# A change to a kernel

A Trainium2 kernel in raw Bass. Each change is traced through the code before it is run; then its result is given, and at the end why.

## The inputs

The reference program's inputs, by name, type and shape:

~~~text
x: float32 [3125, 256]
src: int32 [50000]
dst: int32 [50000]
edge_attr_64: float32 [50000, 64]
edge_weight: float32 [50000]
L0_gnn_W: float32 [256, 256]
L0_gnn_att_src: float32 [8, 32]
L0_gnn_att_dst: float32 [8, 32]
L0_gnn_bias: float32 [256]
L0_gnn_ln_w: float32 [256]
L0_gnn_ln_b: float32 [256]
L0_ffn_router_w: float32 [8, 256]
L0_ffn_w1: float32 [8, 256, 256]
L0_ffn_b1: float32 [8, 256]
L0_ffn_w2: float32 [8, 256, 256]
L0_ffn_b2: float32 [8, 256]
L1_gnn_W1: float32 [256, 576]
L1_gnn_b1: float32 [256]
L1_gnn_W2: float32 [256, 256]
L1_gnn_b2: float32 [256]
L1_gnn_W_ih: float32 [768, 256]
L1_gnn_b_ih: float32 [768]
L1_gnn_W_hh: float32 [768, 256]
L1_gnn_b_hh: float32 [768]
L1_ffn_router_w: float32 [32, 256]
L1_ffn_router_b: float32 [32]
L1_ffn_W1: float32 [32, 256, 64]
L1_ffn_b1: float32 [32, 64]
L1_ffn_W2: float32 [32, 64, 256]
L1_ffn_b2: float32 [32, 256]
L2_gnn_weight: float32 [256, 256]
L2_gnn_bias: float32 [256]
L2_ffn_Wr: float32 [256, 8]
L2_ffn_br: float32 [8]
L2_ffn_W1: float32 [8, 256, 256]
L2_ffn_b1: float32 [8, 256]
L2_ffn_g1: float32 [8, 256]
L2_ffn_be1: float32 [8, 256]
L2_ffn_m1: float32 [8, 256]
L2_ffn_v1: float32 [8, 256]
L2_ffn_W2: float32 [8, 256, 256]
L2_ffn_b2: float32 [8, 256]
L2_ffn_g2: float32 [8, 256]
L2_ffn_be2: float32 [8, 256]
L2_ffn_m2: float32 [8, 256]
L2_ffn_v2: float32 [8, 256]
L2_ffn_Wo: float32 [8, 256, 256]
L2_ffn_bo: float32 [8, 256]
L3_gnn_c1_w1: float32 [256, 256]
L3_gnn_c1_b1: float32 [256]
L3_gnn_c1_w2: float32 [256, 256]
L3_gnn_c1_b2: float32 [256]
L3_gnn_c1_g: float32 [256]
L3_gnn_c1_b: float32 [256]
L3_gnn_bn1_g: float32 [256]
L3_gnn_bn1_b: float32 [256]
L3_gnn_c2_w1: float32 [256, 256]
L3_gnn_c2_b1: float32 [256]
L3_gnn_c2_w2: float32 [256, 256]
L3_gnn_c2_b2: float32 [256]
L3_gnn_c2_g: float32 [256]
L3_gnn_c2_b: float32 [256]
L3_gnn_bn2_g: float32 [256]
L3_gnn_bn2_b: float32 [256]
L3_ffn_gate_w: float32 [256, 16]
L3_ffn_gate_b: float32 [16]
L3_ffn_w1: float32 [16, 256, 512]
L3_ffn_b1: float32 [16, 512]
L3_ffn_w2: float32 [16, 512, 256]
L3_ffn_b2: float32 [16, 256]
L3_ffn_gamma: float32 [256]
L3_ffn_beta: float32 [256]
~~~

## The kernel

This version passes the check below. Parts that the changes do not touch are left out, as marked.

~~~python
# ... lines 1 to 3 stand in the diff
F32 = mybir.dt.float32
I32 = mybir.dt.int32
BF16 = mybir.dt.bfloat16
ALU = mybir.AluOpType
ACT = mybir.ActivationFunctionType
AX = mybir.AxisListType.X
N, D, E = 3125, 256, 50000
P = 125
NB = N // P
K = D // 128
EC = E // P
NT = (E + NB * 127) // 128 + 1
NT += -NT % 32
SLOTS = NT * 128
G = 8
GROUPS = NT // G
U = 4
HEADS, HC = 8, 32
ED = 64
CH = 4
# ... lines 24 to 27 left out
XG = D + 8
def chunk_blocks(c):
    return range(CH * c, min(CH * c + CH, NB))
class Chain:
    def __init__(self, eng, sem, base=0):
        self.eng, self.sem, self.base, self.n = eng, sem, base, 0
        self.meanwhile = None
    def step(self, ins):
        ins.then_inc(self.sem, 1)
        self.n += 1
    def sync(self):
        self.eng.wait_ge(self.sem, self.base + self.n)
    def link(self, ins):
        self.step(ins)
        if self.meanwhile:
            self.meanwhile()
        self.sync()
    def loop(self, i, per):
        body = Chain(self.eng, self.sem, self.base + self.n + i * per)
# ... lines 47 to 59 left out
def phase(nc, name):
    with nc.cleanup_on_exit(), ExitStack() as ctx:
        def sb(what, shape, dt=F32):
            return ctx.enter_context(nc.sbuf_tensor(f"{name}_{what}", shape, dt))
        def sem(what):
            return nc.alloc_semaphore(f"{name}_{what}")
        yield sb, sem
def bc(ap, n):
    return ap.unsqueeze(2).to_broadcast([ap.shape[0], ap.shape[1], n])
def bc_mid(ap, n):
    return ap.unsqueeze(1).to_broadcast([ap.shape[0], n, ap.shape[1]])
def row(ap, n=P):
# ... lines 72 to 80 left out
def place_vectors():
    place, tile, at = {}, 0, 0
    for name, e, f in VECTORS:
        rows = e * f // 128
        if at + rows > 128:
            tile, at = tile + 1, 0
# ... lines 87 to 89 left out
TURNED = [("L1_gnn_W1", 256, 576), ("L0_ffn_router_w", 8, 256)]
# ... lines 91 to 100 left out
AG = 4
AR = 6
ER = 3
def turning(nc, S, A, sb, names):
    natural = {n: sb(n, [128, -(-r // 128), c]) for n, r, c in names}
    turned = {n: sb(n + "_t", [128, -(-c // 128), r]) for n, r, c in names}
    loads, jobs, stores = [], [], []
    for n, r, c in names:
# ... lines 109 to 112 left out
        for a in range(-(-r // 128)):
            for b in range(-(-c // 128)):
                rows, cols = min(128, r - a * 128), min(128, c - b * 128)
# ... lines 116 to 124 left out
class Ranking:
    def __init__(self, S, sb, sem, name, bank, addr, blk):
        self.name, self.bank, self.addr, self.blk = name, bank, addr, blk
        self.key = sb(f"{name}_key", [P, EC])
        self.counted, self.based, self.step = sem(f"{name}_counted"), sem(f"{name}_based"), sem(f"{name}_step")
        self.ge = S.acc[:].rearrange("p t c -> p (t c)").bitcast(BF16)[:, 0:(NB + 1) * EC]\
            .rearrange("p (b e) -> p b e", e=EC)
        self.onehot = S.xn[:].rearrange("p t c -> p (t c)").bitcast(BF16)[:, 0:NB * EC]\
# ... lines 133 to 142 left out
    def dve(self, dve, S, T, meanwhile=None):
        ch = Chain(dve, self.step)
        ge, onehot = self.ge, self.onehot
# ... lines 146 to 195 left out
        self.ch = ch
    def blocks(self, dve, S, T):
        ch = self.ch
# ... lines 199 to 204 left out
    RING = 3
    def __init__(self, S, A, sb, sem):
        self.S, self.A = S, A
        self.addr, self.blk = sb("edge_slot", [P, SC], I32), S.local["src"]
        self.stage, self.pad = sb("edge_stage", [P, self.RING, SG, EW]), sb("edge_pad", [P, EW])
        self.loaded = [sem(f"edge_rows_in{r}") for r in range(self.RING)]
        self.scattered = [sem(f"edge_rows_out{r}") for r in range(self.RING)]
        self.pads_out, self.go = sem("edge_pads_out"), sem("edge_go")
        self.groups, self.columns = 0, 0
# ... lines 214 to 249 left out
def front(nc, S, A, scatter, gat):
    place, ntiles = place_vectors()
    S.column = {name: tile * 128 + at for name, (tile, at, _) in place.items()}
    AGROUPS = EC // AG
    a_src, node, most = gat.a_src, gat.node, gat.most
    with phase(nc, "front") as (sb, sem):
        vec = sb("vec", [128, ntiles, 128])
        turned, loads, jobs, stores = turning(nc, S, A, sb, TURNED)
        vec_zero, consts, pads_set = sem("vec_zero"), sem("consts"), sem("pads_set")
        keys_in, loaded, blocks_turned, blocks_copied, stored = (
            sem(x) for x in ("keys_in", "loaded", "blocks_turned", "blocks_copied", "stored"))
# ... lines 261 to 267 left out
        T = Tables()
        T.one_t, T.ones_p, T.before = sb("one_t", [128, EC]), sb("ones_p", [P, 128]), sb("before", [P, P])
        T.iota_t, T.pad_no = sb("iota_t", [128, NT]), sb("pad_no", [P, PADC])
        T.count, T.total, T.free = sb("count", [P, NB]), sb("total", [128, NB]), sb("free", [128, NB])
        T.tiles_i, T.tiles = sb("tiles_i", [128, NB], I32), sb("tiles", [128, NB])
# ... lines 273 to 276 left out
        src = Ranking(S, sb, sem, "src", 6, scatter.addr, scatter.blk)
# ... lines 278 to 282 left out
        stage = back[0:P, 0:EC, :]
# ... lines 284 to 297 left out
        NW = 5
        work = sb("work", [P, NW, D])
# ... lines 300 to 511 left out
def layer_norm(nc, S, name, turn=True):
# ... lines 513 to 515 left out
        dve_step, var_ready, root_ready = sem("dve_step"), sem("var_ready"), sem("root_ready")
        normed, turned, emptied = sem("blocks_normed"), sem("blocks_turned"), sem("banks_emptied")
# ... lines 518 to 550 left out
def inverse_root(ch, dve, S, src, eps, var, root, inv, var_ready, root_ready, n=1):
# ... lines 552 to 559 left out
class Group:
    def __init__(self, n, slot, turn, least):
        self.n, self.slot, self.turn, self.least = n, slot, turn, least
    def tiles(self):
        return bass.ds(self.n * G, G)
    def next(self):
        return Group(self.n + 1, (self.slot + 1) % U, self.turn + (self.slot + 1) // U, self.least + 1)
    def previous(self):
        return Group(self.n - 1, (self.slot - 1) % U, self.turn + (self.slot - 1) // U, self.least - 1)
    def since(self, back):
        assert isinstance(self.n, int) or self.least >= back
        return self.least >= back
    def tile_since(self, t, back):
        assert isinstance(self.n, int) or self.least * G + t >= back
        return self.least * G + t >= back
def pipeline(eng, *stages, groups=GROUPS):
    def step(i, g):
        for lag, stage in stages:
            n = U * i + (g - lag)
            if not isinstance(i, int):
                stage(Group(n, (g - lag) % U, i + (g - lag) // U, 2 * U + g - lag))
            elif 0 <= n < groups:
                stage(Group(n, n % U, n // U, n))
# ... lines 583 to 590 left out
def gather_groups(pool, ends, table, rows, free, gathered, go, after=None):
# ... lines 592 to 602 left out
def rows_in(q):
    return (q.turn + 1) * 16 * G
def one_hots(dve, S, q, onehot, local, selected):
    dve.tensor_tensor(onehot[:, q.slot % onehot.shape[1]], bc_mid(S.iota[:, 0:P], G), bc(local[:, q.tiles()], P),
                      ALU.is_equal).then_inc(selected, 1)
def even_turn(q):
    return (q.n // 2 + 1) * 16 if isinstance(q.n, int) else (q.turn * (U // 2) + q.slot // 2 + 1) * 16
def accumulate(dve, S, q, ids, width, banks, summed, added, tiles=range(G)):
    for t in tiles:
        b = ids.of(q, t)
        dve.wait_ge(summed, q.n * G + t + 1)
        if q.tile_since(t, 1):
            dve.wait_ge(added, q.n * G + t)
        here = S.acc[:, bass.ds(b, 1), 0:width].rearrange("p a c -> p (a c)")
        dve.tensor_tensor(here, here, S.ps[0:P, t % banks, 0:width], ALU.add).then_inc(added, 1)
def turn(pe, S, q, bank, onehot_b, selected, turned, turned_out, banks=2):
    pe.wait_ge(selected, q.n + 1)
    if q.since(banks):
        pe.wait_ge(turned_out, 2 * (q.n - banks + 1))
    for t in range(G):
        ins = pe.transpose(S.ps[:, bank + q.slot % banks, :].bitcast(BF16)[0:P, t * 128:(t + 1) * 128],
                           onehot_b[:, q.slot % 2, t, :], S.ident_b[:])
    ins.then_inc(turned, 1)
def widen(act, S, q, bank, onehot_b, onehot, onehot_t, turned, turned_out, banks=2):
    act.wait_ge(turned, q.n + 1)
    act.copy(onehot_t[:, q.slot % 2],
             S.ps[:, bank + q.slot % banks, :].bitcast(BF16)[0:P, :].rearrange("p (t e) -> p t e", e=128))\
        .then_inc(turned_out, 1)
    act.copy(onehot[:, q.slot], onehot_b[:, q.slot % 2]).then_inc(turned_out, 1)
class BlockIds:
    def __init__(self, nc, eng, blk):
        self.nc, self.engine, self.blk = nc, eng.engine, blk
    def of(self, q, t):
        if t == 0:
            _, self.values = self.nc.values_load_multi_w_load_instructions(
                self.blk[0:1, q.tiles()], engines=[self.engine], min_val=0, max_val=NB - 1,
                skip_runtime_bounds_check_because="the sort counts the starts of blocks 1 to NB - 1 that lie at or "
                                                  "below the tile, so the id lies in 0 to NB - 1")
        return self.values[t]
# ... lines 642 to 651 left out
def gat(nc, S, A, tables, edges):
    ends, local, blk = S.end["dst"], S.local["dst"], S.blk["dst"]
# ... lines 654 to 656 left out
    with phase(nc, "gat") as (sb, sem):
        dve_step = sem("dve_step")
        ch = Chain(None, dve_step)
        gathered = [sem(f"max_gathered{u}") for u in range(U)]
        go, far_ready, masked, rounded, spread, reduced, merged = (
            sem(f"max_{x}") for x in ("go", "far_ready", "masked", "rounded", "spread", "reduced", "merged"))
        with nc.Block() as block, ExitStack() as ctx:
            def mb(what, shape, dt=F32):
                return ctx.enter_context(nc.sbuf_tensor(f"gat_{what}", shape, dt))
# ... lines 666 to 692 left out
                    def stage(q):
                        dve.wait_ge(spread, q.n * G + t + 1)
                        k = 2 * (t % 4)
                        dve.tensor_reduce(red[:, q.slot, t, :],
                                          S.ps[0:P, k:k + 2, :].rearrange("p k (h e) -> p (k h) e", e=128),
                                          AX, ALU.max).then_inc(reduced, 1)
                    return stage
                def merge(t):
                    def stage(q):
                        b = ids.of(q, t)
                        dve.wait_ge(reduced, q.n * G + t + 1)
                        if q.tile_since(t, 1):
                            dve.wait_ge(merged, q.n * G + t)
                        here = at_block(most, b)
                        dve.tensor_tensor(here, here, red[:, q.slot, t, :], ALU.max).then_inc(merged, 1)
# ... lines 708 to 729 left out
        gathered = [sem(f"gathered{u}") for u in range(U)]
        go, selected, turned, turned_out, looked_up, scoring = (
            sem(x) for x in ("go", "selected", "turned", "turned_out", "looked_up", "scoring"))
        shifted, weighted, scaled, summed, added, self_ready, self_exp, nodes_ready = (
            sem(x) for x in ("shifted", "weighted", "scaled", "summed", "added", "self_ready", "self_exp",
                             "nodes_ready"))
        with nc.Block() as block, ExitStack() as ctx:
            def mb(what, shape, dt=F32):
                return ctx.enter_context(nc.sbuf_tensor(f"gat_{what}2", shape, dt))
# ... lines 739 to 774 left out
                def scale(q):
                    dve.wait_ge(weighted, q.n + 1)
                    v = rows[:, q.slot, :, 0:D].rearrange("e t (h c) -> e t h c", h=HEADS)
                    wt = rows[:, q.slot, :, D:XG].unsqueeze(3).to_broadcast([128, G, HEADS, HC])
                    dve.tensor_tensor(v, v, wt, ALU.mult).then_inc(scaled, 1)
# ... lines 780 to 787 left out
                def weigh(q):
                    act.wait_ge(shifted, q.n + 1)
                    act.activation(rows[:, q.slot, :, D:XG], score[:, q.slot % 2], ACT.Exp).then_inc(weighted, 1)
# ... lines 791 to 796 left out
                def total(q):
                    pe.wait_ge(scaled, q.n + 1)
                    for t in range(G):
                        if q.tile_since(t, 4):
                            pe.wait_ge(added, q.n * G + t - 3)
                        pe.matmul(S.ps[0:P, t % 4, 0:XG], onehot[:, q.slot, t, :], rows[:, q.slot, t, :],
                                  start=True, stop=True).then_inc(summed, 1)
# ... lines 804 to 815 left out
        with nc.Block() as block, ExitStack() as ctx:
            stats = ctx.enter_context(nc.sbuf_tensor("gat_stats", [P, NB, 6], F32))
            mv = ctx.enter_context(nc.sbuf_tensor("gat_mv", [P, NB, 2], F32))
            var, root, inv = (ctx.enter_context(nc.sbuf_tensor(f"gat_{x}", [P, NB], F32)) for x in ("var", "root", "inv"))
# ... lines 820 to 856 left out
def expert_weights(nc, S, A, name, n, rule, weights, bias, comb, comb_t, b2=None, target=None, base=None,
                   picked=None, edges=None):
# ... lines 859 to 864 left out
        col, pair = sb("col", [P, NB]), sb("pair", [P, NB, 2])
        if picked:
            at_f, pair = picked
        dve_step, act_step = sem("dve_step"), sem("act_step")
        loaded, product, exp_ready, exp_done, combined, turned, emptied, biased, added = (
            sem(x) for x in ("loaded", "product", "exp_ready", "exp_done", "combined", "turned", "emptied",
                             "biased", "added"))
# ... lines 872 to 993 left out
        fetched, go, pe_go = sem("constants_fetched"), sem("go"), sem("pe_go")
        loaded = [sem(f"weights_loaded{h}") for h in range(2)]
        done = [sem(f"weights_used{h}") for h in range(2)]
        first, hidden, middle, hidden2, last, added, masks, masked_sem = (
            sem(x) for x in ("first", "hidden", "middle", "hidden2", "last", "added", "masks", "masked"))
# ... lines 999 to 1188 left out
    def __init__(self, function, bias, scale=None):
        self.function, self.tables = function, [bias] + ([scale] if scale else [])
    def apply(self, act, out, in_, mine):
        scale = {"scale": mine[1]} if len(mine) > 1 else {}
# ... lines 1193 to 1212 left out
def mpnn(nc, S, A):
    ends, local, blk = S.end["src"], S.local["src"], S.blk["src"]
    w1t = S.turned["L1_gnn_W1"]
    with phase(nc, "mpnn") as (sb, sem):
        own = sb("own", [P, NB, 3, D], BF16)
        loaded, product, split, out_own, out_other, stored, back_in, taken = (
            sem(x) for x in ("loaded", "product", "split", "out_own", "out_other", "stored", "back_in", "taken"))
        with nc.Block() as block, ExitStack() as ctx:
# ... lines 1221 to 1223 left out
            back = ctx.enter_context(nc.sbuf_tensor("mpnn_back", [128, NT, 2], F32))
# ... lines 1225 to 1273 left out
        gathered = [sem(f"gathered{u}") for u in range(U)]
        edges_in = [sem(f"edges_in{u}") for u in range(2)]
        (go, selected, turned, turned_out, widened, products, messages, joined, rectified, summed, added, ready) = (
            sem(x) for x in ("go", "selected", "turned", "turned_out", "widened", "products", "messages", "joined",
                             "rectified", "summed", "added", "ready"))
        with nc.Block() as block, ExitStack() as ctx:
            def mb(what, shape, dt=F32):
                return ctx.enter_context(nc.sbuf_tensor(f"mpnn_{what}", shape, dt))
# ... lines 1282 to 1305 left out
                def select(q):
                    if q.since(2):
                        dve.wait_ge(widened, q.n - 1)
                    one_hots(dve, S, q, onehot_b, local, selected)
                def message(t):
                    def stage(q):
                        half, m = t // (G // 2), t % (G // 2)
                        if m == 0:
                            dve.wait_ge(edges_in[half], 16 * (q.n + 1))
                        dve.wait_ge(products, q.n * G + t + 1)
                        v = edge[:, half, m, :]
                        dve.tensor_tensor(v, v, S.ps[:, 2 + t % PB, 0:D], ALU.add).then_inc(messages, 1)
                    return stage
                def join(half):
                    def stage(q):
                        if half == 0:
                            dve.wait_ge(gathered[q.slot], rows_in(q))
                        at = slice(half * (G // 2), (half + 1) * (G // 2))
                        dve.wait_ge(messages, q.n * G + at.stop)
                        v = rows[:, q.slot, at, 0:D]
                        dve.tensor_tensor(v, v, edge[:, half], ALU.add).then_inc(joined, 1)
# ... lines 1327 to 1389 left out
def gru(nc, S, A):
    with phase(nc, "gru") as (sb, sem):
# ... lines 1392 to 1397 left out
        (loaded, dve_step, turned, turned_out, aggregated, agg_out, gates, gates_out, sig, cand, tanh) = (
            sem(x) for x in ("loaded", "dve_step", "turned", "turned_out", "aggregated", "agg_out", "gates",
                             "gates_out", "sigmoids", "candidates", "tanhs"))
        with nc.Block() as block:
# ... lines 1402 to 1453 left out
            def _(act):
                for s in range(NB + 4):
                    if s < NB:
# ... lines 1457 to 1461 left out
                        act.copy(degree[:, s % 2, :], S.ps[0:1, s % 2, K * P:(K + 1) * P]).then_inc(turned_out, 1)
# ... lines 1463 to 1506 left out
def ffn1(nc, S, A):
    n = 32
    with phase(nc, "ffn1") as (sb, sem):
# ... lines 1510 to 1512 left out
        with phase(nc, "ffn1m") as (sb2, sem2):
            comb_b = sb2("comb_b", [n, N], BF16)
            sel = sb2("sel", [n, n // 2, 128], BF16)
            steps, zeroed, ready = sem2("steps"), sem2("zeroed"), sem2("ready")
            with nc.Block() as block:
# ... lines 1518 to 1526 left out
                def _(dve):
                    dve.tensor_copy(comb_b[:], comb_t[:]).then_inc(ready, 1)
                    dve.wait_ge(ready, 1)
# ... lines 1530 to 1532 left out
            def last(e):
                v = A["L1_ffn_W2"].rearrange("(q j) h d -> q (j h) d", j=2)
                pick = v[bass.ds(e, 1)] if not isinstance(e, int) else v[e:e + 1]
                return pick.rearrange("a p d -> p a d")
            experts(nc, S, "experts1", n // 2, first, None, last, 128,
                    Layer(ACT.Relu, (S.pcol, S.column["L1_ffn_b1"])), None, comb, S.acc, masked=(sel, comb_b))
            with nc.Block() as block:
                @block.vector
# ... lines 1541 to 1560 stand in the diff
    c.link(tt(s2, s2, rd, ALU.mult))
    c.link(ts(s, s2, 1e-18, None, ALU.max))
    def series():
        c.link(ts(s2m, s2, 0.05, None, ALU.min))
        c.link(ts(r1, s2m, 1.0 / 11, None, ALU.mult))
        c.link(stt(r1, r1, 1.0 / 9, s2m, ALU.add, ALU.mult))
# ... lines 1567 to 1581 left out
    c.link(ts(m, p, -1.0, 1.0, ALU.mult, ALU.add))
    c.link(dve.reciprocal(m, m))
    c.link(stt(p, p, 1.0, m, ALU.add, ALU.mult))
    ask(ACT.Ln, p, p, 1.0, last_of_series)
    c.link(stt(r2, p, 0.5, m, ALU.mult, ALU.mult))
    c.link(tt(r2, r2, r1, ALU.subtract))
# ... lines 1588 to 1596 stand in the diff
    c.link(ts(r1, s2m, 1.0 / 11, None, ALU.mult))
    for k in (9, 7, 5, 3):
        c.link(stt(r1, r1, 1.0 / k, s2m, ALU.add, ALU.mult))
    c.link(ts(r1, r1, 1.0, None, ALU.add))
    c.link(ts(p, s, 1.0 - 2.0 ** -23, None, ALU.min))
    c.link(ts(m, p, -1.0, 1.0, ALU.mult, ALU.add))
    c.link(dve.reciprocal(m, m))
    c.link(stt(p, p, 1.0, m, ALU.add, ALU.mult))
    ask(ACT.Ln, p, p, 1.0)
    c.link(dve.reciprocal(m, s))
    c.link(stt(r2, p, 0.5, m, ALU.mult, ALU.mult))
    c.link(tt(r2, r2, r1, ALU.subtract))
    c.link(ts(m, s2, 0.04, None, ALU.is_gt))
    c.link(tt(r2, r2, m, ALU.mult))
# ... lines 1611 to 1766 stand in the diff
        v, cols = sb("v", [P, NB, D]), sb("cols", [P, 18, NB])
        uT = sb("uT", [128, 2, K, P])
        junk = sb("junk", [P, D])
        tiny = sb("tiny", [P, 12])
        loaded, u_ready, turned, turned_out, product, emptied = (
            sem(x) for x in ("loaded", "u_ready", "turned", "turned_out", "product", "emptied"))
        jobs = []
        with nc.Block() as block:
# ... lines 1775 to 1780 left out
            def _(dve):
                ch = Chain(dve, dve_step)
                tt, ts, stt = dve.tensor_tensor, dve.tensor_scalar, dve.scalar_tensor_tensor
                acc = S.acc[:, :, 0:D]
                x2, V, Y, X, n2, n1, c1, c2, rd, p, m, un, pn, at, g, s2m, r1, r2 = (cols[:, k, :] for k in range(18))
                def ask(func, out, in_, scale):
                    jobs.append((func, out, in_, scale))
                    dve.sem_inc(act_ask, 1)
                    dve.wait_ge(act_done, len(jobs))
                def dots(out, a, b):
                    for t in range(NB):
                        ch.link(dve.tensor_tensor_reduce(junk[:], a[:, t, :], b[:, t, :], 1.0, 0.0, ALU.mult, ALU.add,
                                                         out[:, t:t + 1]))
# ... lines 1794 to 1809 left out
                def combine(out, a, b):
# ... lines 1811 to 1813 left out
                    for t in range(NB):
                        bt = b[:, t, :] if b is not bias else bias[:]
                        ch.step(stt(out[:, t, :], bt, c2[:, t:t + 1], out[:, t, :], ALU.mult, ALU.add))
                    ch.sync()
                def scale(y, by):
# ... lines 1819 to 1831 stand in the diff
                ch.link(tt(g, g, un, ALU.mult))
                ask(ACT.Tanh, g, g, 0.5)
                ch.link(dve.reciprocal(m, un))
                ch.link(tt(g, g, m, ALU.mult))
                scale(acc, g)
                dots(V, S.xn, acc)
# ... lines 1838 to 1886 left out
            def _(act):
                for n, (func, out, in_, scale) in enumerate(jobs[:4]):
                    act.wait_ge(act_ask, n + 1)
                    act.activation(out, in_, func, scale=scale).then_inc(act_done, 1)
# ... lines 1891 to 1896 left out
                for n, (func, out, in_, scale) in enumerate(jobs[4:]):
                    act.wait_ge(act_ask, 4 + n + 1)
                    act.activation(out, in_, func, scale=scale).then_inc(act_done, 1)
# ... lines 1900 to 1920 left out
def ffn2(nc, S, A):
    n = 8
    with phase(nc, "ffn2") as (sb, sem):
# ... lines 1924 to 1927 left out
        with phase(nc, "ffn2a") as (sb2, sem2):
            tmp = sb2("tmp", [128, 2, 3, 2 * n])
            dve_step, ask, done = sem2("dve_step"), sem2("ask"), sem2("done")
            with nc.Block() as block:
# ... lines 1932 to 1937 left out
                def _(dve):
                    ch = Chain(dve, dve_step)
                    for l in range(2):
                        b, g, be, m, var = (S.pcol[:, S.column[f"L2_ffn_{x}{l + 1}"]:S.column[f"L2_ffn_{x}{l + 1}"] + 2 * n]
                                            for x in ("b", "g", "be", "m", "v"))
                        bias, scale = aff[:, l, 0, :], aff[:, l, 1, :]
# ... lines 1944 to 1962 left out
def column_norm(ch, dve, src, stats, mv, sem_ask, sem_done, count, eps, gamma, beta, tmp, affine):
    for k in range(K):
        for c in range(NCHUNK):
            at = CH * c * P
# ... lines 1967 to 1981 left out
def hyperconv(nc, S, A, n, hT):
    ends, local, blk = S.end["dst"], S.local["dst"], S.blk["dst"]
# ... lines 1984 to 2022 left out
            def mb(what, shape, dt=F32):
                return ctx.enter_context(nc.sbuf_tensor(f"conv{n}_{what}", shape, dt))
# ... lines 2025 to 2033 left out
                def select(q):
                    if q.since(U):
                        dve.wait_ge(weighted, (q.n - U + 1) * G)
                    dve.tensor_copy(wts[:, q.slot], S.edge_w[:, q.tiles()]).then_inc(selected, 1)
                    dve.tensor_tensor(onehot_b[:, q.slot], bc_mid(S.iota[:, 0:P], G), bc(local[:, q.tiles()], P),
                                      ALU.is_equal).then_inc(selected, 1)
# ... lines 2040 to 2044 left out
                def weigh(q):
                    act.wait_ge(selected, 2 * q.n + 2)
                    if q.since(U):
                        act.wait_ge(summed, (q.n - U + 1) * G)
                    for t in range(G):
                        act.activation(weight_of[:, q.slot, t, :], onehot_b[:, q.slot, t, :], ACT.Copy,
                                       scale=wts[:, q.slot, t:t + 1]).then_inc(weighted, 1)
# ... lines 2052 to 2054 left out
                def total(q):
                    pe.wait_ge(gathered[q.slot], rows_in(q))
                    for t in range(G):
                        pe.wait_ge(weighted, q.n * G + t + 1)
                        if q.since(1):
                            pe.wait_ge(added, q.n * G + t - 7)
                        pe.matmul(S.ps[0:P, t, 0:D], weight_of[:, q.slot, t, :], rows[:, q.slot, t, :],
                                  start=True, stop=True).then_inc(summed, 1)
# ... lines 2063 to 2066 left out
            def mb(what, shape, dt=F32):
                return ctx.enter_context(nc.sbuf_tensor(f"conv{n}_{what}", shape, dt))
# ... lines 2069 to 2153 left out
def sort_picks(nc, S, A, key, expert_of, node_of, pick_of, w2, w2_in):
    PC, T = 2 * NB, PICK_TILES
    HALF = NE3 // 2
# ... lines 2157 to 2251 left out
def picked_experts(nc, S, A, expert_of, node_of, pick_of, w2, w2_in):
# ... lines 2253 to 2255 left out
    with phase(nc, "mlp") as (sb, sem):
# ... lines 2257 to 2275 left out
        with nc.Block() as block:
# ... lines 2277 to 2285 left out
            def _(pool):
                def gather(q):
# ... lines 2288 to 2292 left out
                    pool.indirect_dma_start(
                        out=rows[:, q.slot, :], out_offset=None, in_=S.rows_b,
                        in_offset=bass.IndirectOffsetOnAxis(ap=gi[:, q.slot, 0:1], axis=0)).then_inc(gathered[q.slot], 16)
# ... lines 2296 to 2355 left out
            def _(dve):
                def fetch(q):
# ... lines 2358 to 2360 left out
                    dve.tensor_copy(bias[:, q.slot, :],
                                    S.pcol[:, bass.ds(e * KF + first_bias, KF)]).then_inc(bias_in, 1)
                def evacuate(q):
                    dve.wait_ge(second, q.n + 1)
                    if q.since(U):
                        dve.wait_ge(stored[q.slot], q.turn * 16)
                    dve.tensor_copy(y[:, q.slot, :], S.ps[:, 4 + q.slot % 2, 0:D]).then_inc(evacuated, 1)
                run(dve, (0, fetch), (2, evacuate))
def ffn3(nc, S, A, out):
    n = NE3
    with phase(nc, "ffn3") as (sb, sem):
        at_f, pair = sb("experts_of", [P, NB, 2]), sb("weights_of", [P, NB, 2])
# ... lines 2373 to 2383 left out
        with phase(nc, "weigh") as (sb2, sem2):
            z = sb2("z", [P, NB, 2, D])
            loaded, weighed = sem2("loaded"), sem2("weighed")
            with nc.Block() as block:
# ... lines 2388 to 2393 left out
                def _(dve):
                    dve.wait_ge(loaded, 16)
                    for j in range(2):
                        if j:
                            dve.wait_ge(weighed, NB)
                        for t in range(NB):
                            dve.scalar_tensor_tensor(S.acc[:, t, 0:D], z[:, t, j, :], pair[:, t, j:j + 1],
                                                     S.acc[:, t, 0:D], ALU.mult, ALU.add).then_inc(weighed, 1)
                    dve.wait_ge(weighed, 2 * NB)
    with phase(nc, "final") as (sb, sem):
# ... lines 2404 to 2406 left out
        loaded, dve_step, var_ready, root_ready, finished, stored = (
            sem(x) for x in ("loaded", "dve_step", "var_ready", "root_ready", "finished", "stored"))
        with nc.Block() as block:
            @block.sync
            def _(sp):
# ... lines 2412 to 2414 left out
                sp.dma_start(out.rearrange("(t p) c -> p t c", p=P), S.x[:]).then_inc(stored, 16)
                sp.wait_ge(stored, 16)
# ... lines 2417 to 2429 left out
                ch.link(dve.tensor_tensor(S.x[:], S.x[:], y, ALU.add))
                dve.sem_inc(finished, 1)
def plan(nc, S, A, out):
    return [
        lambda: up_to_messages(nc, S, A),
        lambda: layer_norm(nc, S, "ln2"),
# ... lines 2436 to 2442 stand in the diff
        lambda: layer_norm(nc, S, "ln6"),
        lambda: hypergraph(nc, S, A),
        lambda: layer_norm(nc, S, "ln7"),
        lambda: ffn3(nc, S, A, out),
    ]
def build(nc, A, out):
    S = Shared()
    with ExitStack() as ctx:
        def sb(name, shape, dt=F32):
            return ctx.enter_context(nc.sbuf_tensor(name, shape, dt))
# ... lines 2453 to 2488 left out
~~~

## The check

Each version is built for the chip and then run in the instruction-level simulator with its race detector on. The run must end, and the outputs must be finite and agree with the reference within bounds. A version can fail by a data race, a semaphore race, a deadlock, NaN or inf, wrong values, a read of memory that it has not written, or a refusal by the build. The simulator fills memory that was never written with NaN and refuses most reads of bytes that still belong to an earlier tile.

## Change 1, to the kernel above

~~~diff
--- before.py
+++ after.py
@@ -1,3 +1,4 @@
+import itertools
 from contextlib import ExitStack, contextmanager
 import concourse.bass as bass
 from concourse import mybir
@@ -1541,20 +1542,20 @@
                 def _(dve):
                     ch = Chain(dve, steps)
                     ch.link(dve.scalar_tensor_tensor(S.x[:], S.acc[:, :, 0:D], 0.0, S.x[:], ALU.max, ALU.add))
-def coefficients(c, dve, b, X, Y, V, w, ask):
+def coefficients(c, dve, b, X, Y, V, w, own_share, ask):
     tt, ts, stt = dve.tensor_tensor, dve.tensor_scalar, dve.scalar_tensor_tensor
     den, rd, A, B, s2, s2m, r1, s, p, m, r2, cw, large = (b(k) for k in range(13))
-    c.step(stt(A, V, -2.0, Y, ALU.mult, ALU.add))
+    c.step(stt(A, V, 2.0, Y, ALU.mult, ALU.subtract))
     c.step(ts(B, X, -1.0, 1.0, ALU.mult, ALU.add))
     c.link(tt(den, X, Y, ALU.mult))
-    c.step(tt(s2, A, X, ALU.add))
+    c.step(tt(s2, X, A, ALU.subtract))
     c.link(stt(den, V, -2.0, den, ALU.mult, ALU.add))
     c.step(ts(rd, den, 1.0, MIN_NORM, ALU.add, ALU.max))
     c.step(ts(s2, s2, 0.0, None, ALU.max))
     c.link(ts(den, den, 1.0, 0.0, ALU.add, ALU.max))
     c.step(ts(cw, B, MIN_NORM, None, ALU.max))
     c.link(dve.reciprocal(rd, rd))
-    c.step(ts(A, A, 1.0, None, ALU.add))
+    c.step(ts(own_share, A, -1.0, None, ALU.add))
     c.link(tt(den, den, rd, ALU.mult))
     c.step(tt(cw, cw, w, ALU.mult))
     c.link(tt(s2, s2, den, ALU.mult))
@@ -1588,9 +1589,6 @@
     c.link(tt(r2, r2, large, ALU.mult))
     c.link(tt(r1, r1, r2, ALU.add))
     c.link(tt(cw, cw, r1, ALU.mult))
-    c.step(stt(A, A, -1.0, cw, ALU.mult, ALU.mult))
-    c.link(tt(B, B, cw, ALU.mult))
-    return A, B
 def artanh_ratio(c, dve, s2, s, s2m, r1, p, m, r2, ask):
     tt, ts, stt = dve.tensor_tensor, dve.tensor_scalar, dve.scalar_tensor_tensor
     c.link(ts(s2m, s2, 0.05, None, ALU.min))
@@ -1611,156 +1609,219 @@
     c.link(tt(r1, r1, r2, ALU.add))
 def hyperbolic(nc, S, A):
     ends, local, blk = S.end["dst"], S.local["dst"], S.blk["dst"]
-    FILL_EVERY = 2
-    COEF = 41
+    W = 2 * G
+    NS = NT // W
+    RING = 3
+    COEF = 38
     with phase(nc, "hyp") as (sb, sem):
-        dve_step, act_ask, act_done = sem("dve_step"), sem("act_ask"), sem("act_done")
+        dve_step = sem("dve_step")
         ch = Chain(None, dve_step)
         with ExitStack() as ctx:
-            nodes = ctx.enter_context(nc.sbuf_tensor("hyp_nodes", [P, NB, D + 8], F32))
+            nodes = ctx.enter_context(nc.sbuf_tensor("hyp_nodes", [P, NB, D + 1], F32))
             junk = ctx.enter_context(nc.sbuf_tensor("hyp_junk", [128, 2, D], F32))
             stored, filled = sem("stored"), sem("filled")
             with nc.Block() as block:
                 @block.sync
                 def _(sp):
                     sp.wait_ge(filled, 1)
-                    sp.dma_start(S.rows.rearrange("(t p) c -> p t c", p=P), nodes[:]).then_inc(stored, 16)
+                    sp.dma_start(S.rows_c.rearrange("(t p) c -> p t c", p=P), nodes[:]).then_inc(stored, 16)
                     sp.wait_ge(stored, 16)
                 @block.vector
                 def _(dve):
                     ch.eng = dve
                     ch.step(dve.memset(S.acc[:], 0.0))
-                    ch.step(dve.tensor_copy(nodes[:, :, 0:D], S.xn[:]))
-                    ch.link(dve.memset(nodes[:, :, D:], 0.0))
+                    ch.link(dve.tensor_copy(nodes[:, :, 0:D], S.xn[:]))
                     for t in range(NB):
                         ch.link(dve.tensor_tensor_reduce(junk[0:P, t % 2, :], S.xn[:, t, :], S.xn[:, t, :], 1.0, 0.0,
                                                          ALU.mult, ALU.add, nodes[:, t, D:D + 1]))
                     ch.sync()
                     dve.sem_inc(filled, 1)
-            gathered = [sem(f"gathered{u}") for u in range(U)]
-            (go, selected, turned, turned_out, looked_up, dotted, ready, scaled, summed, added,
-             coef_step) = (
-                sem(x) for x in ("go", "selected", "turned", "turned_out", "looked_up", "dotted",
-                                 "coefs_ready", "scaled", "summed", "added", "coef_step"))
+            gathered = [sem(f"gathered{u}") for u in range(2 * RING)]
+            (go, selected, turned, opened, looked_up, columns_in, dotted, own_in, act_ask, act_done, coef_step, ready,
+             weighed, summed, added) = (
+                sem(x) for x in ("go", "selected", "turned", "opened", "looked_up", "columns_in", "dotted", "own_in",
+                                 "act_ask", "act_done", "coef_step", "coefs_ready", "weighed", "summed", "added"))
             jobs = []
             with nc.Block() as block, ExitStack() as ctx2:
                 def mb(what, shape, dt=F32):
                     return ctx2.enter_context(nc.sbuf_tensor(f"hyp_{what}", shape, dt))
-                rows = mb("rows", [128, U, G, XG])
-                onehot_b, onehot = mb("onehot_b", [128, 2, G, P], BF16), mb("onehot", [128, U, G, P])
-                onehot_t = mb("onehot_t", [P, 2, G, 128])
-                X, V = mb("X", [128, 2, G]), mb("V", [128, 2, G])
-                Y, wts = mb("Y", [128, 2, G]), mb("wts", [128, 2, G])
-                cols = mb("cols", [128, 2, 13, G])
-                LB = 3
+                rows = mb("rows", [128, RING, W, D + 1])
+                onehot_b = mb("onehot_b", [128, RING, W, P], BF16)
+                room = S.xT[:].rearrange("p k n -> p (k n)")
+                weight_of = room[:, 0:W * P].rearrange("p (t e) -> p t e", e=P)
+                onehot_t = room[0:P, W * P:W * (P + 128)].rearrange("p (t e) -> p t e", e=128)
+                X, V = mb("X", [128, 2, W]), mb("V", [128, 2, W])
+                Y, wts = mb("Y", [128, 2, W]), mb("wts", [128, 2, W])
+                cols = mb("cols", [128, 2, 13, W])
+                LB = 4
+                def bank_of(t):
+                    return S.ps[:, 4 + t % LB, 0:D + 1]
+                def blocks_of(eng, k):
+                    _, values = nc.values_load_multi_w_load_instructions(
+                        blk[0:1, k * W:(k + 1) * W], engines=[eng.engine], min_val=0, max_val=NB - 1,
+                        skip_runtime_bounds_check_because="the sort counts the starts of blocks 1 to NB - 1 that lie at "
+                                                          "or below the tile, so the id lies in 0 to NB - 1")
+                    return values
                 @block.gpsimd
                 def _(pool):
-                    gather_groups(pool, ends, S.rows, rows, summed, gathered, go)
+                    for n in range(GROUPS):
+                        u, k = n % (2 * RING), n // 2
+                        if n >= 2 * RING:
+                            pool.wait_ge(summed, (n - 2 * RING + 1) * G)
+                        for t in range(G):
+                            pool.indirect_dma_start(
+                                out=rows[:, k % RING, (n % 2) * G + t, :], out_offset=None, in_=S.rows_c,
+                                in_offset=bass.IndirectOffsetOnAxis(ap=ends[:, n * G + t:n * G + t + 1], axis=0))\
+                                .then_inc(gathered[u], 16)
                 @block.vector
                 def _(dve):
-                    ids = BlockIds(nc, dve, blk)
-                    def columns(q):
-                        h = q.slot % 2
-                        dve.wait_ge(gathered[q.slot], rows_in(q))
-                        dve.tensor_copy(wts[:, h], S.edge_w[:, q.tiles()]).then_inc(dotted, 1)
-                        dve.tensor_copy(Y[:, h], rows[:, q.slot, :, D]).then_inc(dotted, 1)
-                    def dot(q, t):
-                        h = q.slot % 2
-                        dve.wait_ge(looked_up, q.n * G + t + 1)
-                        src = S.ps[:, 5 + t % LB, 0:D + 1]
-                        dve.tensor_copy(X[:, h, t:t + 1], src[:, D:D + 1]).then_inc(dotted, 1)
-                        if t >= 2:
-                            dve.wait_ge(dotted, 2 * (q.n * (G + 1) + t))
-                        elif q.since(1):
-                            dve.wait_ge(dotted, 2 * (q.n * (G + 1) + t - 1))
-                        dve.tensor_tensor_reduce(junk[:, t % 2, :], src[:, 0:D], rows[:, q.slot, t, 0:D],
-                                                 1.0, 0.0, ALU.mult, ALU.add, V[:, h, t:t + 1]).then_inc(dotted, 1)
-                    def coefs(q):
-                        h = q.slot % 2
-                        add = [lambda t=t: accumulate(dve, S, q.previous(), ids, D + 1, 4, summed, added, [t])
-                               for t in range(G)] if q.since(1) else []
-                        more = not isinstance(q.n, int) or q.n + 1 < GROUPS
-                        dots = [lambda t=t: dot(q.next(), t) for t in range(G)] if more else []
-                        gaps = iter(add[:4] + dots[:LB] + add[4:] + dots[LB:])
+                    def select(k):
+                        if k >= RING:
+                            dve.wait_ge(turned, 2 * (k - RING + 1))
+                            dve.wait_ge(weighed, (k - RING + 1) * W)
+                        dve.tensor_tensor(onehot_b[:, k % RING], bc_mid(S.iota[:, 0:P], W),
+                                          bc(local[:, k * W:(k + 1) * W], P), ALU.is_equal).then_inc(selected, 1)
+                    def columns(k):
+                        for u in range(2):
+                            dve.wait_ge(gathered[(2 * k + u) % (2 * RING)], 16 * G * (k // RING + 1))
+                        dve.tensor_copy(wts[:, k % 2], S.edge_w[:, k * W:(k + 1) * W]).then_inc(columns_in, 1)
+                        dve.tensor_copy(Y[:, k % 2], rows[:, k % RING, :, D]).then_inc(columns_in, 1)
+                    def dot(k, t):
+                        n = k * W + t
+                        dve.wait_ge(looked_up, n + 1)
+                        if n >= 2:
+                            dve.wait_ge(dotted, n - 1)
+                        dve.tensor_tensor_reduce(junk[:, t % 2, :], bank_of(t)[:, 0:D], rows[:, k % RING, t, 0:D],
+                                                 1.0, 0.0, ALU.mult, ALU.add, V[:, k % 2, t:t + 1]).then_inc(dotted, 1)
+                    def add(k, t, b):
+                        n = k * W + t
+                        dve.wait_ge(summed, n + 1)
+                        if n >= 1:
+                            dve.wait_ge(added, n)
+                        here = S.acc[:, bass.ds(b, 1), 0:D + 1].rearrange("p a c -> p (a c)")
+                        dve.tensor_tensor(here, here, S.ps[0:P, t % 2, 0:D + 1], ALU.add).then_inc(added, 1)
+                    def coefs(k):
+                        h = k % 2
+                        sums = [lambda t=t, b=b: add(k - 1, t, b) for t, b in enumerate(blocks_of(dve, k - 1))] \
+                            if k >= 1 else []
+                        dots = [lambda t=t: dot(k + 1, t) for t in range(W)] if k + 1 < NS else []
+                        gaps = iter([work for pair in itertools.zip_longest(sums, dots) for work in pair if work])
                         def fill():
                             work = next(gaps, None)
                             if work:
                                 work()
-                        def fill_some():
-                            if c.n % FILL_EVERY == 0:
-                                fill()
-                        c = Chain(dve, coef_step, q.n * COEF)
-                        c.meanwhile = fill_some
+                        c = Chain(dve, coef_step, k * COEF)
+                        c.meanwhile = fill
                         asked = [0]
                         def ask(func, out, in_, scale, gap):
-                            if isinstance(q.n, int) and q.n < 2:
+                            if k < 2:
                                 jobs.append((func, out, in_, scale))
                             asked[0] += 1
                             dve.sem_inc(act_ask, 1)
                             gap()
-                            dve.wait_ge(act_done, q.n * 3 + asked[0])
-                        dve.wait_ge(dotted, 2 * (q.n + 1) * (G + 1))
-                        if more:
-                            columns(q.next())
-                        al, be = coefficients(c, dve, lambda k: cols[:, h, k, :], X[:, h], Y[:, h], V[:, h], wts[:, h],
-                                              ask)
-                        c.link(dve.tensor_copy(rows[:, q.slot, :, D], al))
+                            dve.wait_ge(act_done, k * 3 + asked[0])
+                        dve.wait_ge(columns_in, 2 * (k + 1))
+                        dve.wait_ge(dotted, (k + 1) * W)
+                        dve.wait_ge(own_in, (k + 1) * W)
+                        if k + 1 < NS:
+                            columns(k + 1)
+                        coefficients(c, dve, lambda j: cols[:, h, j, :], X[:, h], Y[:, h], V[:, h], wts[:, h],
+                                     rows[:, k % RING, :, D], ask)
                         dve.sem_inc(ready, 1)
                         for work in gaps:
                             work()
                         assert c.n == COEF, c.n
-                    def first_dots(q):
-                        if isinstance(q.n, int) and q.n == 0:
-                            columns(q)
-                            for t in range(G):
-                                dot(q, t)
-                    pipeline(dve, (0, lambda q: one_hots(dve, S, q, onehot_b, local, selected)),
-                             (0, first_dots), (1, coefs))
-                    accumulate(dve, S, Group(GROUPS - 1, (GROUPS - 1) % U, GROUPS // U, GROUPS - 1), ids, D + 1, 4,
-                               summed, added)
+                    select(0)
+                    columns(0)
+                    for t in range(W):
+                        dot(0, t)
+                    for k in range(NS):
+                        if k + 1 < NS:
+                            select(k + 1)
+                        coefs(k)
+                    for t, b in enumerate(blocks_of(dve, NS - 1)):
+                        add(NS - 1, t, b)
                 @block.scalar
                 def _(act):
-                    def answer(q):
-                        h = q.slot % 2
-                        for n, (func, out, in_, scale) in enumerate(jobs[3 * h:3 * h + 3]):
-                            act.wait_ge(act_ask, q.n * 3 + n + 1)
-                            act.activation(out, in_, func, scale=scale).then_inc(act_done, 1)
-                        act.wait_ge(ready, q.n + 1)
-                        for t in range(G):
-                            v = rows[:, q.slot, t, 0:D]
-                            act.activation(v, v, ACT.Copy, scale=cols[:, h, 3, t:t + 1]).then_inc(scaled, 1)
-                    pipeline(act, (0, lambda q: widen(act, S, q, 4, onehot_b, onehot, onehot_t, turned, turned_out, 1)),
-                             (1, answer))
+                    def open_half(k, half):
+                        act.wait_ge(turned, 2 * k + half + 1)
+                        if k >= 1:
+                            act.wait_ge(looked_up, (k - 1) * W + (half + 1) * G)
+                        act.copy(onehot_t[:, half * G:(half + 1) * G, :],
+                                 S.ps[:, 2 + half, :].bitcast(BF16)[0:P, :].rearrange("p (t e) -> p t e", e=128))\
+                           .then_inc(opened, 1)
+                    def own(k, t):
+                        n = k * W + t
+                        act.wait_ge(looked_up, n + 1)
+                        act.copy(X[:, k % 2, t:t + 1], bank_of(t)[:, D:D + 1]).then_inc(own_in, 1)
+                    def weigh(k, t):
+                        if t == 0:
+                            act.wait_ge(ready, k + 1)
+                        if k >= 1:
+                            act.wait_ge(summed, (k - 1) * W + t + 1)
+                        act.activation(weight_of[:, t, :], onehot_b[:, k % RING, t, :], ACT.Copy,
+                                       scale=cols[:, k % 2, 11, t:t + 1]).then_inc(weighed, 1)
+                    def answer(k, n):
+                        func, out, in_, scale = jobs[3 * (k % 2) + n]
+                        act.wait_ge(act_ask, k * 3 + n + 1)
+                        act.activation(out, in_, func, scale=scale).then_inc(act_done, 1)
+                    answers = {3: 0, 5: 1, 9: 2}
+                    for half in range(2):
+                        open_half(0, half)
+                    for t in range(W):
+                        own(0, t)
+                    for k in range(NS):
+                        if k + 1 < NS:
+                            for half in range(2):
+                                open_half(k + 1, half)
+                        for t in range(W):
+                            if k >= 1:
+                                weigh(k - 1, t)
+                            if k + 1 < NS:
+                                own(k + 1, t)
+                            if t in answers:
+                                answer(k, answers[t])
+                    for t in range(W):
+                        weigh(NS - 1, t)
                 @block.tensor
                 def _(pe):
-                    ids = BlockIds(nc, pe, blk)
-                    def look_up(tiles):
-                        def stage(q):
-                            if tiles[0] == 0:
-                                pe.wait_ge(turned_out, 2 * q.n + 2)
-                            for t in tiles:
-                                b = ids.of(q, t)
-                                if t >= LB:
-                                    pe.wait_ge(dotted, 2 * (q.n * (G + 1) + t - LB + 2))
-                                elif q.since(1):
-                                    before = t + LB if t + 2 * LB >= G else t + 2 * LB
-                                    pe.wait_ge(dotted, 2 * (q.n * (G + 1) - (G + 1) + before + 2))
-                                pe.matmul(S.ps[:, 5 + t % LB, 0:D + 1], onehot_t[:, q.slot % 2, t, :],
-                                          nodes[:, bass.ds(b, 1), 0:D + 1].rearrange("p a c -> p (a c)"),
-                                          start=True, stop=True).then_inc(looked_up, 1)
-                        return stage
-                    def total(tiles):
-                        def stage(q):
-                            for t in tiles:
-                                pe.wait_ge(scaled, q.n * G + t + 1)
-                                if q.tile_since(t, 4):
-                                    pe.wait_ge(added, q.n * G + t - 3)
-                                pe.matmul(S.ps[0:P, t % 4, 0:D + 1], onehot[:, q.slot, t, :],
-                                          rows[:, q.slot, t, 0:D + 1], start=True, stop=True).then_inc(summed, 1)
-                        return stage
-                    pipeline(pe, (0, lambda q: turn(pe, S, q, 4, onehot_b, selected, turned, turned_out, 1)),
-                             (2, total(range(4))), (0, look_up(range(LB))),
-                             (2, total(range(4, G))), (0, look_up(range(LB, G))))
+                    def turn_half(k, half):
+                        if half == 0:
+                            pe.wait_ge(selected, k + 1)
+                        if k >= 1:
+                            pe.wait_ge(opened, 2 * (k - 1) + half + 1)
+                        for t in range(G):
+                            ins = pe.transpose(S.ps[:, 2 + half, :].bitcast(BF16)[0:P, t * 128:(t + 1) * 128],
+                                               onehot_b[:, k % RING, half * G + t, :], S.ident_b[:])
+                        ins.then_inc(turned, 1)
+                    def look_up(k, t, b):
+                        n = k * W + t
+                        if t % G == 0:
+                            pe.wait_ge(opened, 2 * k + t // G + 1)
+                        if n >= LB:
+                            pe.wait_ge(dotted, n - LB + 1)
+                            pe.wait_ge(own_in, n - LB + 1)
+                        pe.matmul(bank_of(t), onehot_t[:, t, :],
+                                  nodes[:, bass.ds(b, 1), :].rearrange("p a c -> p (a c)"),
+                                  start=True, stop=True).then_inc(looked_up, 1)
+                    def total(k, t):
+                        n = k * W + t
+                        pe.wait_ge(weighed, n + 1)
+                        if n >= 2:
+                            pe.wait_ge(added, n - 1)
+                        pe.matmul(S.ps[0:P, t % 2, 0:D + 1], weight_of[:, t, :], rows[:, k % RING, t, :],
+                                  start=True, stop=True).then_inc(summed, 1)
+                    for k in range(-1, NS + 1):
+                        new = k + 1 < NS
+                        if new:
+                            for half in range(2):
+                                turn_half(k + 1, half)
+                            blocks = blocks_of(pe, k + 1)
+                        for t in range(W):
+                            if k >= 1:
+                                total(k - 1, t)
+                            if new:
+                                look_up(k + 1, t, blocks[t])
     with phase(nc, "hypn") as (sb, sem):
         dve_step, act_ask, act_done = sem("dve_step"), sem("act_ask"), sem("act_done")
         w, bias = sb("w", [128, K, D]), sb("bias", [P, D])
@@ -1819,13 +1880,14 @@
                     for t in range(NB):
                         ch.step(ts(y[:, t, :], y[:, t, :], by[:, t:t + 1], None, ALU.mult))
                     ch.sync()
+                dots(x2, S.xn, S.xn)
+                ch.link(ts(g, x2, -1.0, 1.0, ALU.mult, ALU.add))
+                scale(acc, g)
                 for t in range(NB):
                     ch.step(stt(acc[:, t, :], S.xn[:, t, :], S.acc[:, t, D:D + 1], acc[:, t, :], ALU.mult, ALU.add))
                 ch.sync()
                 dots(n2, acc, acc)
-                dots(x2, S.xn, S.xn)
                 norm(un, n2, p, m)
-                ch.link(ts(g, x2, -1.0, 1.0, ALU.mult, ALU.add))
                 ch.link(ts(g, g, MIN_NORM, None, ALU.max))
                 ch.link(dve.reciprocal(g, g))
                 ch.link(ts(g, g, 2.0, MIN_NORM, ALU.mult, ALU.max))
@@ -2436,7 +2498,7 @@
         lambda: mpnn(nc, S, A),
         lambda: layer_norm(nc, S, "ln3"),
         lambda: ffn1(nc, S, A),
-        lambda: layer_norm(nc, S, "ln4"),
+        lambda: layer_norm(nc, S, "ln4", turn=False),
         lambda: hyperbolic(nc, S, A),
         lambda: layer_norm(nc, S, "ln5"),
         lambda: ffn2(nc, S, A),
~~~

### Trace

1. The diff in order.
 - An `itertools` import.
 - `coefficients`: gains `own_share`, flips the sign of `A`, drops its last two products and its return.
 - `hyperbolic`: `W = 16`, `NS = 26`, `COEF = 38`; `nodes` narrows to D+1; the table becomes `S.rows_c`; `rows` is a ring of 3; `weight_of` and `onehot_t` move into `S.xT`; PSUM banks become 0-1 sums, 2-3 transposes, 4-7 lookups.
 - All four engine programs are unrolled, with new semaphores `opened`, `columns_in`, `own_in`, `weighed`.
 - `hypn`: `acc` is scaled by 1 - x2 before the own share is added.
 - `plan`: ln4 gets `turn=False`.

2. Algebra. The old own coefficient was -(Y - 2V + 1)·cw. The new `A` is 2V - Y, and `own_share` is A - 1, multiplied by cw through `weight_of`. These are equal. The old neighbour coefficient was (1 - X)·cw; X belongs to the destination node, so the factor moves to `scale(acc, g)` after the sum. `s2` is X - A = X - 2V + Y, as before. `cw` is index 11, and `scale=cols[:, k % 2, 11, t:t + 1]` reads index 11. The values agree.

3. `COEF`. One step, one link and the copy of `al` are gone: 41 - 3 = 38. The assert holds.

4. Space and shapes. NT is 416, so GROUPS = 52 and NS = 26. `room` needs 16·(125+128) = 4048 elements per partition; if `S.xT` holds K·N = 6250 fp32, it fits. The definitions of `S.xT` and `S.rows_c` are left out. Eight transposes of 128 bf16 columns fill exactly 2 KiB, one bank.

5. Is a `rows` slot overwritten early? Group n ≥ 6 waits for `summed` at (n-5)·8, the last sum over group n-6. `columns(k)` waits for 128·(k//3+1), the full count for turn k//3. Later increments on that semaphore come only after a chain through ready, weighed and summed, so no intermediate count is relied upon. Closed.

6. Are `X` and `cols` reused early? `own(k+1,t)` follows `weigh(k-1,0)`, which waits for `ready` at k, hence the coefficients of coefs(k-1) are finished. `cols` slot h is rewritten in coefs(k+2), after all `add(k,·)` ran in coefs(k+1), each behind `summed` and so behind `weighed`. This holds for the last trip too, where no `select` runs. Closed.

7. PSUM. A lookup in bank 4+t%4 waits for `dotted` and `own_in` at n-3, covering both readers of tile n-4. The two readers, DVE `dot` and ACT `own`, both read the bank after `looked_up` n+1, and nothing orders them with each other. The Trainium skill's PSUM page says that two different engines reading one bank and quadrant at once also collide. Is this ordered anywhere? `own(k,t)` waits only for `looked_up`; `dot(k,t)` waits only for `looked_up` and its own engine's `dotted` n-1. No line closes it: `bank_of(t)[:, 0:D]` on one engine and `bank_of(t)[:, D:D + 1]` on the other touch the same bank and partitions. Whether the check's detector reports two reads is not shown by the printed lines. A possible fault stands here.

8. Progress. ACT takes requests in a fixed place: `answers = {3: 0, 5: 1, 9: 2}`, after `own(k+1,t)`. DVE does one item per `c.link` through `fill`. Can an item before a request need ACT to be past that request's place?
 The links before the first request are: den, den, den, rd, den, s2, s2, s. That is 8 fills.
 Middle trip: the items alternate add, dot, so 8 fills reach dot(k+1,3). It needs look_up 3, behind total(k-1,3), which needs weigh(k-1,3), issued before answer 0. It fits.

9. First trip, k = 0. `sums` is empty, so the `zip_longest` list holds dots only, and 8 fills reach dot(1,7). look_up(1,7) is n = 23 and needs `own_in` at 20, given by own(1,3), before answer 0. It just fits.
 After answer 0, ACT does own(1,4) and own(1,5) and stops at answer 1 with `own_in` = 22. That lets look_up go to n = 25, t = 9, which is 10 dots.
 After answer 1, ACT runs to own(1,9) and stops at answer 2 with `own_in` = 26. That lets look_up go to n = 29, t = 13, which is 14 dots.
 So DVE may do at most 10 fills before the second request and 14 before the third.

10. How many fills come before the third request? `ask(ACT.Ln, p, p, 1.0, last_of_series)` is the last of three; the others lie in the left-out lines. Before it stand 8 links, the links of `series()` (at least three printed), and the links for m, its reciprocal and p. That is 14 already. `p` also needs a value before `ts(m, p, ...)`; its line is left out, and the sibling `artanh_ratio` uses a link for it. `series` appears to continue into the left-out lines too.
 With 15 fills, dot(1,14) waits for `looked_up` 31; PE waits for `own_in` 27; ACT waits for `act_ask` 3; DVE has not yet raised it. That is a cycle.
 If `series` is instead the gap of the first request, its third link is the eleventh fill: dot(1,10) waits for look_up n = 26, which needs `own_in` 23, behind answer 1, whose request follows the gap. That is a cycle as well.

11. The last trip has sums only, no lookups, so the lookup limit vanishes there. `add(k-1,t)` needs weigh(k-1,t), so 8 adds before request 0 would reach add(24,7), which needs weigh(24,7). ACT stops at t = 3 on answer 0 in trip 25. With `dots` empty, the fifth fill, add(24,4), waits for `summed` of tile 4; PE waits for `weighed` of tile 4; ACT waits for `act_ask` 76; DVE raises that only after all eight links. This needs no unseen line.
 Check: at k = 25, `k + 1 < NS` is 26 < 26, false, so `dots = []`, and the 16 sums are taken one per link. ACT at k = 25 runs weigh(24,0..3) and then `answer(25, 0)`. The cycle is closed by printed lines alone.

12. Weighing. The cycle of step 11 is certain on every schedule, and step 9's first-trip limit probably stops the run sooner. The two unordered reads of step 7 are a possible rival, depending on the detector. The forecast is a hang: DVE, PE and ACT waiting on each other around `act_ask`.

Verdict before the run: it deadlocks (chance of passing: 6 in 100).

### Result

The version failed with a data race.

~~~text
PsumBankConflict: PSUM bank conflict (core 0): DVE READ(ps) and the earlier Activation READ(ps) both use PSUM bank 4, partitions 0-31, and nothing orders them: the earlier instruction is Activation instruction #1449 and engine DVE is only synchronized with Activation instructions through #1447.
Prior Instruction I-37271 : ACT TensorCopy wait:S[hyp_looked_up]>=1 out=[dt.float32@hyp_X_set:[[32, 128], [1, 1]]] in=[dt.float32@ps_set+2304:[[4096, 128], [1, 1]]]  update:S[hyp_own_in]++1
Current Instruction I-29297 : DVE TENSOR_TENSOR_REDUCE wait:S[hyp_looked_up]>=1 out=[dt.float32@hyp_junk_set:[[512, 128], [1, 256]], dt.float32@hyp_V_set:[[32, 128], [1, 1]]] in=[dt.float32@ps_set+2048:[[4096, 128], [1, 256]], dt.float32@hyp_rows_set:[[12336, 128], [1, 256]], 0, 1] isa_opcode=174 verify=True op_name=TENSOR_TENSOR_REDUCE rd1_en=True subdim=0 shape=CustomDveShape.TTSS imm2=0.0 row=1 perf_max=0 stateful=False 
~~~

## Trying a fix

Step 7 found it: PSUM bank 4, partitions 0-31; DVE's `hyp_junk` read is `dot(0, 0)`, ACT's instruction #1449 into `hyp_X` is `own(0, 0)`, synchronized only through #1447. `dot` must await `own_in`. Steps 9 and 11's cycles need the fills kept in ACT's tile order.

~~~diff
--- before.py
+++ after.py
@@ -1690,4 +1690,5 @@
                         n = k * W + t
                         dve.wait_ge(looked_up, n + 1)
+                        dve.wait_ge(own_in, n + 1)
                         if n >= 2:
                             dve.wait_ge(dotted, n - 1)
@@ -1706,9 +1707,12 @@
                             if k >= 1 else []
                         dots = [lambda t=t: dot(k + 1, t) for t in range(W)] if k + 1 < NS else []
-                        gaps = iter([work for pair in itertools.zip_longest(sums, dots) for work in pair if work])
+                        gaps = iter([work for pair in itertools.zip_longest(sums, dots) for work in pair])
+                        taken = [0]
                         def fill():
-                            work = next(gaps, None)
-                            if work:
-                                work()
+                            if taken[0] < 2 * (3, 5, 9, W)[asked[0]] + 2:
+                                taken[0] += 1
+                                work = next(gaps, None)
+                                if work:
+                                    work()
                         c = Chain(dve, coef_step, k * COEF)
                         c.meanwhile = fill
@@ -1730,5 +1734,6 @@
                         dve.sem_inc(ready, 1)
                         for work in gaps:
-                            work()
+                            if work:
+                                work()
                         assert c.n == COEF, c.n
                     select(0)
~~~

The `own_in` wait puts `own` before `dot` on each bank. `own(k + 1, t)` precedes the answer at t, so the new wait fits the order of requests. Empty places kept in `gaps` give each tile two turns in the first and last trips, and the cap of 8, 12 and 20 turns before the three requests holds whatever the left-out links number. `COEF` is untouched. What remains is an unseen race or wrong values behind the first fault. Chance of passing: 83 in 100.

The patched version passed the check.

The pass confirms that the `own_in` wait orders the two readers; no run tested the two `gaps` hunks alone, nor was the patched version run on a chip. The patch cures the fault. It gives up the overlap of two reads of one tile, and the empty turns can put off some fills. "whatever the left-out links number" overstates: after trip 0, `own(k + 1, 9)` needs fifteen turns behind it before DVE waits for answer 2, and the cap sets only an upper limit. That enough links stand there rests on left-out lines and on the pass. In the message `hyp_junk` is an output of `dot(0, 0)`; the DVE read is of `ps`, and it is DVE that is synchronized with ACT only through #1447. "must await" is too strong as well: the rule on banks would also be met by `own` awaiting `dot`.

## Why change 1 failed

The deciding rule is in the Trainium skill's PSUM page: two engines may not use one bank and quadrant at once, even for two reads of disjoint columns. In the passing kernel DVE did both reads; the change gives to ACT's `own` the one made there by `dve.tensor_copy(X[:, h, t:t + 1], src[:, D:D + 1])`. A chip would be harmed whenever the reads overlap: by that page the run ends with status 1004 and colliding reads mostly return wrong data.

The trace in hindsight. Step 7 found the exact pair and cited the rule, then left it open with "Whether the check's detector reports two reads is not shown by the printed lines". Step 12 then called it "a possible rival" behind a hang, although `dot(0, t)` and `own(0, t)` run before the first `coefs`.

The hang of step 11 follows from the code but was not run: the filter `if work` packs the sums of trip 25, and the fifth fill waits behind `answer(25, 0)`. The first-trip hang of steps 9 and 10 is likely, resting partly on left-out links. In the patched version a None alternates with the sums or dots in both trips, so four items precede the first request, and the loop after `ready` skips the Nones left over.

To carry over. When a change moves one of two accesses to the same PSUM bank and quadrant to another engine, reads included, check that semaphores order the two accesses with each other, not only each with the producing matmul. Disjoint columns do not help.
